# A change to a kernel

A Trainium2 kernel in raw Bass for eight cores. Each change is traced through the code before it is run; then its result is given, and at the end why.

## The kernel

This version passes the check below. Parts that the changes do not touch are left out, as marked.

~~~python
from contextlib import ExitStack
import concourse.bass as bass
from concourse import mybir
F32 = mybir.dt.float32
U8 = mybir.dt.uint8
BF16 = mybir.dt.bfloat16
ALU = mybir.AluOpType
ACT = mybir.ActivationFunctionType
AX_X = mybir.AxisListType.X
P = 128
NCORES = 8
SEQ, DM = 256, 256
T = SEQ // P
EPS = 1e-5
BANK = 512
DIN, NSTATE, TAPS, RANK = 512, 16, 4, 64
CH = DIN // P
W = CH * SEQ
PAD = TAPS - 1
ROW = PAD + SEQ + PAD
XD = RANK + 2 * NSTATE
ONES_ROW = XD
C_CONVW, C_CONVB, C_D, C_ALOG = 0, CH * TAPS, CH * TAPS + CH, CH * TAPS + 2 * CH
# ... lines 24 to 33 left out
NH, DK, LAT, ROPE = 8, 128, 32, 32
KEYW = LAT + ROPE + 1
QROW = 64
DH = 64
H1 = DM // DH
FF, LR = 1024, 64
MASKED = -1e30
PAIRS = NH // 2
QUADS = PAIRS + H1
COLS = {}
# ... lines 44 to 59 left out
GROUPS = {"head": HEAD, "inproj": INPROJ, "proj": PROJ, "context": CONTEXT, "layers": LAYERS}
# ... lines 61 to 78 left out
def carve(region, shapes):
    views, at = {}, 0
    for name, shape in shapes:
        n = columns(shape)
        view = region[0:shape[0], at:at + n]
        if len(shape) == 3:
            view = view.rearrange("p (a b) -> p a b", a=shape[1])
        elif len(shape) == 4:
            view = view.rearrange("p (a b c) -> p a b c", a=shape[1], b=shape[2])
        views[name] = view
        at += n
    return views
def chunks(ap):
# ... lines 92 to 98 stand in the diff
    decay_ready inject_ready injected scanned c_mm read_dve read_pool y_summed
    spare_mm spare_saved gate_ready gated gated_turned gated_act gated_dve k1c_mm k1c_saved v1c_saved k1c_turned k1c_t_saved outproj_mm
# ... lines 101 to 110 stand in the diff
        def sb(name, shape, dt=F32):
            return stack.enter_context(nc.sbuf_tensor(name, shape, dt))
        s = {n: stack.enter_context(nc.semaphore(n)) for n in SEMAPHORES}
        region = {g: sb(f"{g}_sb", [P, group_columns(g)]) for g in GROUPS}
        w = {}
        for g, shapes in GROUPS.items():
            w.update(carve(region[g], shapes))
        ident, cols, in_x, in_z, xp_w, dt_w, out_w = (w[n] for n in "ident cols in_x in_z xp_w dt_w out_w".split())
        lcols, ctx_sb, wk0, wv0, wq0, wq0t, wo0, wkv1 = (w[n] for n in "lcols ctx wk0 wv0 wq0 wq0t wo0 wkv1".split())
        wf, w_dq, w_kv, uq_t, uk_t, uv_t, w_o, fold_q = (w[n] for n in "wf w_dq w_kv uq_t uk_t uv_t w_o fold_q".split())
        wq1, wlkv1, wo1, u1, v1w, u2, v2w = (w[n] for n in "wq1 wlkv1 wo1 u1 v1w u2 v2w".split())
        rows = sb("rows", [P, NROWS])
        mask_u8 = sb("mask_u8", [1, SEQ], U8)
# ... lines 124 to 137 left out
        xdbl = sb("xdbl", [P, 2, SEQ])
        bt = sb("bt", [P, 2, T, 2 * NSTATE])
        b_region = sb("b_region", [P, NSTATE * SEQ])
# ... lines 141 to 154 left out
        gated = inject[:, 1, :].rearrange("p (t c k) -> p t c k", t=T, c=CH)
# ... lines 156 to 159 left out
        c_norm = sb("c_norm", [P, T, DC])
        c0_t = sb("c0_t", [P, 2, SEQ])
        c1_t = sb("c1_t", [P, 2, SEQ])
        context_kv = carve(sb("context_kv", [P, 4 * SEQ]), (("k0_t", (P, 2, SEQ)), ("v0_t", (P, 2, SEQ))))
# ... lines 164 to 170 stand in the diff
        g_sc = sb("g_sc", [P, 2])
        qb = sb("qb", [P, 2])
        kb_row = sb("kb_row", [1, SEQ])
        k1c = sb("k1c", [P, T, DM])
# ... lines 175 to 180 left out
        var = sb("var_sb", [P, T])
        rstd = sb("rstd_sb", [P, T])
        scales = sb("scales", [P, 4])
        after_soft = {**carve(soft_region, (("buv_rep", (P, NH, P)), ("k_sq", (P, T * DM)))),
# ... lines 185 to 197 stand in the diff
        ckvn = sb("ckvn", [P, T, LAT])
        v1 = sb("v1", [P, 4, DM])
        k_ss = sb("k_ss_sb", [P, 4 * T])
        ms = sb("ms_sb", [P, 2, 4 * T])
        rms = sb("rms_sb", [P, 2, 4 * T])
        q_rms = rms[:, 1, :].rearrange("p (t h) -> p t h", t=T)
        ps = stack.enter_context(nc.psum_tensor("ps", [P, 8 * BANK], F32))
        BK = [ps[:, BANK * i:BANK * (i + 1)] for i in range(8)]
        D = [ps[:, 2 * BANK * i:2 * BANK * (i + 1)] for i in range(4)]
        Y, INJECT = D[0], [D[1], D[2]]
        DT = [D[0], D[2]]
        CB, SPARE = BK[6], BK[7]
# ... lines 210 to 216 stand in the diff
        c_dram = nc.dram_tensor("c_scratch", [2, NPOOL, SEQ], F32, kind="Internal").ap()
        c_in = [[s[f"c_{way}_{g}"] for g in range(len(C_GROUPS))] for way in ("first", "second")]
        def col(name, c=0, n=P):
            at = COLS[name][0] + c
            return lcols[0:n, at:at + 1]
        def row(name, n=DM):
            return rows[:, ROWS[name]:ROWS[name] + n]
        def half(ap, h):
            return ap[:, h * BANK:(h + 1) * BANK]
# ... lines 226 to 235 left out
        def _(sp):
            sp.dma_start(x_sb[:, :, :], dram["x"].rearrange("p (t d) -> p t d", t=T)).then_inc(s["x_in"], 16)
            for g in ("head", "inproj", "proj", "context"):
                sp.dma_start(region[g][:, :], dram[g]).then_inc(s[f"{g}_in"], 16)
# ... lines 240 to 257 left out
        def _(pool):
# ... lines 259 to 324 left out
            pool.tensor_tensor(buv_rep[:, :, :], ones[:, :].unsqueeze(1).broadcast_to([P, NH, P]),
                               lcols[:, COLS["buv"][0]:COLS["buv"][0] + NH].unsqueeze(2).broadcast_to([P, NH, P]), ALU.mult).then_inc(s["buv_rep"], 1)
# ... lines 327 to 330 left out
            def add_bias(n, name):
                pool.wait_ge(s["normed"], T * n + T)
                pool.tensor_tensor(x_sb[:, :, :], x_sb[:, :, :], row(name).unsqueeze(1).broadcast_to([P, T, DM]), ALU.add).then_inc(s["x_biased"], 1)
            def rms_root(k):
                pool.wait_ge(s["ms"], k + 1)
                pool.tensor_tensor(rms[:, k, :], ms[:, k, :], half_c[:, 0:4 * T], ALU.pow).then_inc(s["rms"], 1)
# ... lines 337 to 342 left out
            inverse_root(2)
            pool.wait_ge(s["bias_folded"], 1)
            add_bias(2, "bo")
            inverse_root(3)
# ... lines 347 to 352 stand in the diff
        def _(act):
# ... lines 354 to 360 stand in the diff
                               scale=cols[:, d, C_CONVW + TAPS * c:C_CONVW + TAPS * c + 1]).then_inc(s["conv_first"], 1)
            def conv_silu(d, c):
                act.wait_ge(s["conv_sum"], d * CH + c + 1)
                act.activation(xc[d][:, c, :], xc[d][:, c, :], ACT.Silu).then_inc(s["xc_ready"], 1)
# ... lines 365 to 367 left out
            for c in range(CH):
# ... lines 369 to 376 left out
            act.activation(xdbl[0:XD, 0, :], BK[6][0:XD, 0:SEQ], ACT.Copy).then_inc(s["xdbl_saved"], 1)
# ... lines 378 to 380 left out
            def soft_exp(d, h):
                act.wait_ge(s["sp_abs"], 2 * d + h + 1)
                act.activation(half(soft[d]["exp"], h), half(soft[d]["abs"], h), ACT.Exp, scale=-1.0).then_inc(s["sp_exp"], 1)
# ... lines 384 to 406 left out
            def spare(name):
# ... lines 408 to 416 left out
                elif name in ("k0", "v0"):
                    dst, bias = {"k0": (k0_t, "bk"), "v0": (v0_t, "bv")}[name]
# ... lines 419 to 435 left out
            for step in range(STEPS):
                d, n = divmod(step, NSTATE)
                lo, hi = (1, SEQ) if d == 0 else (0, SEQ - 1)
# ... lines 439 to 448 left out
                for c in range(CH):
                    at = c * NSTATE + state_of(step)
                    if n == 0 and c % 2 == 0:
                        act.wait_ge(s["delta_ready"], 2 * d + c // 2 + 1)
                    last = act.activation(chunks(decay[step % DBUF])[:, c, lo:hi], chunks(delta[d])[:, c, lo:hi], ACT.Exp,
                                          scale=a_neg[:, d, at:at + 1])
                    if step == 0 and c % 2:
# ... lines 456 to 458 left out
                        copy(du_t[0][:, :, 2 * h * P:(2 * h + 2) * P], half(D[1], h).rearrange("p (t e) -> p t e", t=T)).then_inc(s["du_t_saved"], 1)
# ... lines 460 to 462 left out
            act.activation(tern[:, 0, :], wf.rearrange("p c n -> p (c n)"), ACT.Abs, accum_out=scales[:, 0:1]).then_inc(s["abs_done"], 1)
            spare("ternary")
            act.wait_ge(s["gated_turned"], 1)
            copy(gated[:, 0, :, :].rearrange("p c k -> p (c k)"), half(D[2], 0)).then_inc(s["gated_act"], 1)
            act.wait_ge(s["k1c_mm"], 1)
            copy(k1c[:, :, :].rearrange("p t d -> p (t d)"), SPARE)
            act.activation(c_sq[:, :], SPARE, ACT.Square).then_inc(s["k1c_saved"], 1)
            def turned(n, g=None, b=None):
                act.wait_ge(s["turned"], T * n + 1)
                if g is None:
                    act.activation(x_t[:, :, 0:P], BK[4][:, 0:2 * P].rearrange("p (c k) -> p c k", c=2), ACT.Copy).then_inc(s["turned_act"], 1)
                else:
                    act.activation(x_t[:, 0, 0:P], BK[4][:, 0:P], ACT.Identity, scale=col(g), bias=col(b))
                    act.activation(x_t[:, 1, 0:P], BK[4][:, P:2 * P], ACT.Identity, scale=col(g, 1), bias=col(b, 1)).then_inc(s["turned_act"], 1)
# ... lines 477 to 491 stand in the diff
            turned(0)
            for c in range(T):
                act.wait_ge(s["max0"], c + 1)
                act.activation(pe_[:, 0, c * SEQ:(c + 1) * SEQ], BK[c][:, 0:SEQ], ACT.Exp,
                               bias=negm[:, 0, c:c + 1], accum_out=rsum[:, c, 0:1]).then_inc(s["exp0"], 1)
            act.wait_ge(s["p0_turned"], 1)
            act.activation(p_t[:, 0, 0:SEQ], BK[6][:, 0:SEQ], ACT.Copy).then_inc(s["p0_act"], 1)
            act.wait_ge(s["k1c_mm"], 2)
            copy(v1[:, 0:2, :].rearrange("p t d -> p (t d)"), BK[4]).then_inc(s["v1c_saved"], 1)
            turned(1)
            act.wait_ge(s["k1c_turned"], 1)
            copy(k1_t[:, :, 0:SEQ], SPARE.rearrange("p (c k) -> p c k", c=2)).then_inc(s["k1c_t_saved"], 1)
            act.wait_ge(s["fold_mm"], 2)
            prod = BK[2][QROW:QROW + LAT + 1, 0:NH * (LAT + 1)].rearrange("p (h n) -> p h n", h=NH)
            act.activation(fold_v[:, :, :].rearrange("p c n -> p (c n)"), BK[6], ACT.Copy).then_inc(s["fold_saved"], 1)
            turned(2)
            act.activation(fold_q[QROW:QROW + LAT + 1, :, 0:LAT], prod[:, :, 0:LAT], ACT.Copy).then_inc(s["fold_saved"], 1)
            act.activation(fold_q[QROW:QROW + LAT + 1, :, KEYW - 1:KEYW], prod[:, :, LAT:LAT + 1], ACT.Copy).then_inc(s["fold_saved"], 1)
            act.wait_ge(s["cq_mm"], 1)
            act.activation(cq[QROW:QROW + LAT, :], BK[1][QROW:QROW + LAT, 0:SEQ], ACT.Identity,
                           bias=lcols[QROW:QROW + LAT, COLS["bdq"][0]:COLS["bdq"][0] + 1]).then_inc(s["cq_saved"], 1)
            def head_saved(q):
                act.wait_ge(s["head_mm"], q + 1)
                act.activation(qh[:, 2 * q:2 * q + 2, :], half(D[3], q % 2).rearrange("p (h n) -> p h n", h=2), ACT.Copy,
                               scale=sc_mla).then_inc(s["head_saved"], 1)
            def quad_turned(quad):
                act.wait_ge(s["p_turned"], quad + 1)
                if quad >= 2:
                    act.wait_ge(s["pv_mm"], quad - 1)
                act.activation(p_t[:, quad % 2, 0:BANK], turned_in(quad)[:, 0:BANK], ACT.Copy).then_inc(s["pt_act"], 1)
# ... lines 522 to 525 left out
            head_saved(2)
            exps(1, D[1], 4, SEQ)
            head_saved(3)
            for q in range(PAIRS):
                quad_turned(q)
                if q + 2 < PAIRS:
                    exps(q + 2, D[q % 2], 4, SEQ)
            heads_out(PAIRS)
            turned(3, "lnl_g", "lnl_b")
# ... lines 535 to 555 stand in the diff
            for i, m in enumerate(H_CHUNKS):
                act.wait_ge(s["h_mm"], i + 1)
                act.activation(h_sb[:, m, :], H_BANKS[i][:, 0:SEQ], ACT.Gelu_apprx_tanh,
                               bias=col("b1", m)).then_inc(s["gelu"], 1)
            act.wait_ge(s["qt_mm"], 1)
            act.activation(qt5[:, :], BK[2][:, SEQ:2 * SEQ], ACT.Copy).then_inc(s["qt_saved"], 1)
        @block.tensor
        def _(pe):
            def rows_times(dst, src_t, weight, lo=0, n=DM, kp=(P, P)):
# ... lines 565 to 575 left out
            spin = ones[:, :].bitcast(BF16)
            def keep_warm(n, bank):
                for _ in range(n):
                    pe.matmul(bank[:, 0:SEQ], spin[:, 0:P], spin, start=True, stop=True, skip_group_check=True)
            def turn_rows(banks, src, width=DM):
                for c in range(2):
                    n = min(P, width - c * P)
                    for t in range(T):
                        at = c * SEQ if banks[0] is banks[1] else 0
                        last = pe.transpose(banks[c][0:n, at + t * P:at + (t + 1) * P], src[:, t, c * P:c * P + n], ident[:, :])
                return last
            pe.wait_ge(s["consts"], 2)
            keep_warm(22, BK[6])
            pe.wait_ge(s["head_in"], 16)
            for c in range(2):
                for t in range(T):
                    pe.wait_ge(s["m_normed"], t + 1)
                    last = pe.transpose(BK[6 + c][:, t * P:(t + 1) * P], m_norm[:, t, c * P:(c + 1) * P], ident[:, :])
# ... lines 594 to 600 stand in the diff
                last.then_inc(s["inproj_mm"], 1)
            for t in range(T):
                for c in range(2):
                    last = pe.matmul(half(Y, t), norm_t[:, c, t * P:(t + 1) * P], in_z[:, c, :], start=c == 0, stop=c == 1)
                last.then_inc(s["z_mm"], 1)
            def x_proj(d):
                if d:
                    pe.wait_ge(s["xdbl_saved"], d)
                for c in range(CH):
                    pe.wait_ge(s["xc_ready"], d * CH + c + 1)
# ... lines 611 to 614 left out
            def b_turned(d):
# ... lines 616 to 618 left out
                for t in range(T):
                    at = (d * T + t) * 2 * NSTATE
                    last = pe.transpose(SPARE[:, at:at + 2 * NSTATE], xdbl[RANK:RANK + 2 * NSTATE, d, t * P:(t + 1) * P],
                                        ident[RANK:RANK + 2 * NSTATE, RANK:RANK + 2 * NSTATE])
                last.then_inc(s["bt_mm"], 1)
# ... lines 624 to 630 stand in the diff
                    last = dt_proj(DT[0][:, c * SEQ:(c + 1) * SEQ], 0, c)
                last.then_inc(s["dt_mm"], 1)
            b_turned(0)
# ... lines 634 to 670 left out
            def c_row(step):
# ... lines 672 to 674 left out
                at = RANK + NSTATE + state_of(step)
# ... lines 676 to 769 left out
            for t in range(T):
                tile_turned(0, t)
                for c in range(2):
                    last = pe.matmul(BK[t][:, 0:SEQ], x_t[:, c, t * P:(t + 1) * P], gq_t[:, c, :], start=False, stop=c == 1,
                                     skip_group_check=True)
# ... lines 775 to 799 left out
            for h in range(NH):
                at = h % 4 * LAT
# ... lines 802 to 804 left out
            for h in range(NH):
                at = h * (LAT + 1)
# ... lines 807 to 829 left out
            pe.wait_ge(s["bias_folded"], 1)
            for t in range(T):
# ... lines 832 to 835 left out
                if t == T - 1:
                    last_q.then_inc(s["cq_mm"], 1)
                    last.then_inc(s["kk_mm"], 1)
            def head(q):
                if q >= 2:
                    pe.wait_ge(s["head_saved"], q - 1)
                for hh in range(2):
                    last = pe.matmul(half(D[3], q % 2)[:, hh * SEQ:(hh + 1) * SEQ], fold_q[QROW:QROW + LAT + 1, 2 * q + hh, :], cq[QROW:QROW + LAT + 1, :], start=True, stop=True)
                last.then_inc(s["head_mm"], 1)
            def score(q):
                if q >= 2:
                    pe.wait_ge(s["pexp"], 4 * (q - 1))
                pe.wait_ge(s["head_saved"], q + 1)
                for c in range(T):
                    for hh in range(2):
                        at = (c * 2 + hh) * SEQ
                        last = pe.matmul(D[q % 2][:, at:at + SEQ], qh[:, 2 * q + hh, c * P:(c + 1) * P], kk[:, :], start=True, stop=True)
                    last.then_inc(s["scored"], 1)
            def turn_p(quad, n, keys):
                if turned_in(quad) is not TB:
                    pe.wait_ge(s["pexp"], quad_rows(quad))
                    keep_warm(3, turned_in(quad))
                elif quad:
# ... lines 859 to 869 stand in the diff
                    pe.wait_ge(s["head_saved"], PAIRS)
                pe.wait_ge(s["pt_dve"], q + 1)
                pe.wait_ge(s["pt_act"], q + 1)
                for kc in range(2):
                    for hh in range(2):
                        h = 2 * q + hh
                        at = h % 4 * LAT
                        last = pe.matmul(BK[6 + h // 4][at:at + LAT, 0:SEQ], ckvn[:, kc, :],
                                         p_t[:, q % 2, (hh * 2 + kc) * SEQ:(hh * 2 + kc + 1) * SEQ], start=kc == 0, stop=kc == 1)
                last.then_inc(s["pv_mm"], 1)
            def attend(turn_quad, score_quad, values_quad, n):
                for q in range(n):
                    if q + 2 < n:
                        score_quad(q + 2)
                    turn_quad(q)
                    if q:
                        values_quad(q - 1)
                values_quad(n - 1)
            def heads_out(k, weight):
                pe.wait_ge(s["o_act"], k + 1)
                pe.wait_ge(s["o_dve"], k + 1)
                for t in range(T):
                    for c in range(2):
                        last = pe.matmul(BK[2 + t][:, 0:DM], o_t[:, c, t * P:(t + 1) * P], weight[:, c, :], start=c == 0, stop=c == 1)
                    last.then_inc(s["out1_mm"], 1)
            keep_warm(2, BK[0])
            pe.wait_ge(s["cq_saved"], 1)
            pe.wait_ge(s["kones"], 3)
            pe.wait_ge(s["fold_saved"], 3)
            head(0)
            head(1)
            pe.wait_ge(s["kk_saved"], 1)
            for t in range(T):
                last = pe.transpose(BK[5][:, t * LAT:(t + 1) * LAT], kk[0:LAT, t * P:(t + 1) * P], ident[0:LAT, 0:LAT])
            last.then_inc(s["ckvn_mm"], 1)
            pe.wait_ge(s["x_added"], 3 * T)
            score(0)
            score(1)
            head(2)
            head(3)
# ... lines 910 to 918 stand in the diff
                for c in range(2):
# ... lines 920 to 956 stand in the diff
                    pe.wait_ge(s["pexp"], quad_rows(PAIRS + 3))
                pe.wait_ge(s["pt_dve"], quad + 1)
                pe.wait_ge(s["pt_act"], quad + 1)
                at = h % 2 * DH
                for kc in range(4):
# ... lines 962 to 985 stand in the diff
            keep_warm(2, BK[2])
            for t in range(T):
                tile_turned(4, t)
                for c in range(2):
                    last = pe.matmul(BK[2][:, t * P:(t + 1) * P], u1[:, c, :], x_t[:, c, t * P:(t + 1) * P], start=c == 0, stop=c == 1)
# ... lines 991 to 993 left out
            for i, m in enumerate(H_CHUNKS):
                if i == FF // P - 1:
                    pe.wait_ge(s["gelu"], 1)
                at = i % 2 * LR
                pe.matmul(H_BANKS[i][:, 0:SEQ], v1w[at:at + LR, i // 2 * P:(i // 2 + 1) * P], p5_t[at:at + LR, :],
                          start=True, stop=True).then_inc(s["h_mm"], 1)
            for i, m in enumerate(H_CHUNKS):
                if i % 2 == 0:
                    pe.wait_ge(s["gelu"], i + 2)
                at = i % 2 * LR
                last = pe.matmul(BK[2][at:at + LR, SEQ:2 * SEQ], u2[:, m, :], h_sb[:, m, :], start=i < 2, stop=i >= FF // P - 2)
            last.then_inc(s["qt_mm"], 1)
            pe.wait_ge(s["qt_saved"], 1)
            for t in range(T):
# ... lines 1008 to 1014 stand in the diff
            dve.wait_ge(s["x_in"], 16)
            for t in range(T):
                dve.bn_stats(m_stats[:, t, :], x_sb[:, t, :]).then_inc(s["m_stats"], 1)
# ... lines 1018 to 1021 left out
            dve.tensor_scalar(m_var[:, :], m_moments[:, :, 1], EPS, None, ALU.add).then_inc(s["m_var"], 1)
            dve.wait_ge(s["m_rstd"], 1)
            for t in range(T):
                dve.tensor_scalar(m_norm[:, t, :], x_sb[:, t, :], m_moments[:, t, 0:1], m_rstd[:, t:t + 1],
                                  ALU.subtract, ALU.mult).then_inc(s["m_normed"], 1)
# ... lines 1027 to 1029 left out
            def conv(d, c, pair):
                for k in range(1, TAPS):
                    at = PAD * 2 - k if d else k
# ... lines 1033 to 1040 left out
            def strip(d, k):
                at = SEQ - 1 if d else 0
# ... lines 1043 to 1079 left out
                    dve.tensor_scalar(a_neg[:, :, :], a_exp[:, :, :], -1.0, None, ALU.mult).then_inc(s["a_ready"], 1)
# ... lines 1081 to 1115 left out
            for step in range(STEPS):
# ... lines 1117 to 1122 left out
                if step == 2:
# ... lines 1124 to 1127 left out
                    dve.tensor_scalar(c_var[:, :], c_moments[:, :, 1], EPS, None, ALU.add).then_inc(s["c_var"], 1)
                    dve.tensor_scalar(g_sc[:, :], lcols[:, COLS["ln1_g"][0]:COLS["ln1_g"][0] + 2], sc_attn0, None, ALU.mult).then_inc(s["gq_scaled"], 1)
                if step == 4:
                    dve.wait_ge(s["c_rstd"], 1)
                    for t in range(T):
                        dve.tensor_scalar(c_norm[:, t, :], ctx_sb[:, t, :], c_moments[:, t, 0:1], c_rstd[:, t:t + 1],
                                          ALU.subtract, ALU.mult).then_inc(s["c_normed"], 1)
# ... lines 1135 to 1137 left out
            for t in range(T):
                k = STEPS - 1
                dve.tensor_tensor(chunks(readout[:, k % RO, :])[:, :, t * P:(t + 1) * P], chunks(state[k % HBUF])[:, :, t * P:(t + 1) * P],
                                  CB[:, t * P:(t + 1) * P].unsqueeze(1).broadcast_to([P, CH, P]), ALU.mult).then_inc(s["read_dve"], 1)
            dve.wait_ge(s["gate_ready"], 2)
            for t in range(T):
                dve.wait_ge(s["y_summed"], STEPS + t)
                dve.scalar_tensor_tensor(out=half(gated_t, t), in0=half(Y, t), scalar=0.5, in1=half(gate, t), op0=ALU.mult,
                                         op1=ALU.mult).then_inc(s["gated"], 1)
            dve.wait_ge(s["gated_turned"], 2)
            dve.tensor_copy(gated[:, 1, :, :].rearrange("p c k -> p (c k)"), half(D[2], 1)).then_inc(s["gated_dve"], 1)
            dve.memset(kk[LAT + ROPE:P, :], 0.0).then_inc(s["kones"], 1)
            dve.memset(cq[QROW + LAT:QROW + LAT + 1, :], 1.0).then_inc(s["kones"], 1)
# ... lines 1151 to 1159 stand in the diff
                twice = n in (0, 3)
                def normed(t):
                    dve.wait_ge(s["rstd"], T * n + t + 1)
                    dve.tensor_scalar(nrm[:, t, :], x_sb[:, t, :], moments[:, t, 0:1], rstd[:, t:t + 1], ALU.subtract,
                                      ALU.mult).then_inc(s["normed"], 1)
                for t in range(T):
                    if add is not None:
                        add(t)
# ... lines 1168 to 1176 left out
                    dve.tensor_scalar(var[:, t:t + 1], moments[:, t, 1:2], 1.0 + EPS if twice else 1.0, EPS * EPS if twice else EPS,
                                      ALU.mult, ALU.add).then_inc(s["var"], 1)
                normed(1)
            def adder(banks, name, done=0):
                def add(t):
                    dve.wait_ge(s[name], done + t + 1)
                    dve.tensor_tensor(x_sb[:, t, :], banks[t][:, 0:DM], x_sb[:, t, :], ALU.add).then_inc(s["x_added"], 1)
# ... lines 1184 to 1198 left out
            dve.tensor_scalar(scales[:, 1:2], scales[:, 1:2], 1.0 / (DM * DM), EPS, ALU.mult, ALU.max).then_inc(s["scale_step"], 1)
            dve.wait_ge(s["scale_step"], 1)
            dve.tensor_scalar(scales[:, 2:3], scales[:, 1:2], 0.5, None, ALU.mult).then_inc(s["scale_step"], 1)
            dve.tensor_scalar(scales[:, 3:4], scales[:, 1:2], -0.5, None, ALU.mult).then_inc(s["scale_step"], 1)
# ... lines 1203 to 1207 left out
            dve.tensor_scalar(tern[:, 1, :], flat, scales[:, 2:3], scales[:, 1:2], ALU.is_gt, ALU.mult).then_inc(s["tern_step"], 1)
            dve.tensor_scalar(tern[:, 2, :], flat, scales[:, 3:4], scales[:, 1:2], ALU.is_lt, ALU.mult).then_inc(s["tern_step"], 1)
# ... lines 1210 to 1212 left out
            dve.reciprocal(rinv[:, :, 0:1], rsum[:, :, 0:1]).then_inc(s["rinv0"], 1)
            dve.wait_ge(s["c_rms"], 1)
            k_heads = k1c[:, :, :].rearrange("p t (h d) -> p (t h) d", d=DH)
            dve.tensor_tensor(k_heads, k_heads, c_rms[:, :].unsqueeze(2).broadcast_to([P, 4 * T, DH]), ALU.mult).then_inc(s["k1c_normed"], 1)
            dve.wait_ge(s["tern_step"], 2)
            dve.tensor_tensor(flat, tern[:, 1, :], tern[:, 2, :], ALU.subtract).then_inc(s["tern_ready"], 1)
            dve.wait_ge(s["rinv0"], 1)
            dve.wait_ge(s["x_biased"], 1)
            def add_scaled(t):
                dve.wait_ge(s["out0_mm"], t + 1)
                dve.scalar_tensor_tensor(out=x_sb[:, t, :], in0=BK[2 + t][:, 0:DM], scalar=rinv[:, t, 0:1], in1=x_sb[:, t, :],
                                         op0=ALU.mult, op1=ALU.add).then_inc(s["x_added"], 1)
# ... lines 1225 to 1227 left out
            dve.wait_ge(s["fold_mm"], 3)
            dve.wait_ge(s["rows_in"], 16)
            dve.tensor_tensor(row("bo"), BK[3][:, 0:DM], row("bo"), ALU.add).then_inc(s["bias_folded"], 1)
            turned(2)
            dve.wait_ge(s["kk_mm"], 1)
            dve.wait_ge(s["kones"], 3)
            dve.tensor_scalar(kk[0:LAT + ROPE, :], BK[3][0:LAT + ROPE, 0:SEQ], col("bkv", 0, LAT + ROPE), None, ALU.add).then_inc(s["kk_saved"], 1)
# ... lines 1235 to 1262 stand in the diff
                dve.tensor_copy(o_t[:, 1, :], BK[7][:, 0:SEQ]).then_inc(s["o_dve"], 1)
            def quad_turned(quad):
                dve.wait_ge(s["p_turned"], quad + 1)
                if quad >= 2:
                    dve.wait_ge(s["pv_mm"], quad - 1)
                dve.tensor_copy(p_t[:, quad % 2, BANK:2 * BANK], turned_in(quad)[:, BANK:2 * BANK]).then_inc(s["pt_dve"], 1)
            quad_max(0, D[0], 4)
            quad_max(1, D[1], 4)
            quad_norm(0, 4, SEQ)
# ... lines 1272 to 1276 left out
            quad_norm(2, 4, SEQ)
            quad_norm(3, 4, SEQ)
            quad_turned(2)
            quad_turned(3)
            heads_summed(PAIRS)
            dve.wait_ge(s["x_biased"], 2)
            layernorm(3, adder(BK[2:4], "out1_mm"))
            turned(3, "lnl_g", "lnl_b")
            dve.wait_ge(s["k_sq"], 1)
# ... lines 1286 to 1309 stand in the diff
            heads_summed(QUADS)
            dve.wait_ge(s["x_biased"], 3)
            layernorm(4, adder(BK[2:4], "out1_mm", T))
            turned(4)
            dve.wait_ge(s["x_biased"], 4)
            add = adder(BK[4:6], "y_mm")
            for t in range(T):
                add(t)
def quad_rows(quads):
    return 4 * quads if quads <= PAIRS else 4 * PAIRS + 2 * (quads - PAIRS)
# ... lines 1320 to 1393 left out
~~~

## The check

Each version is built for the chip and then run in the instruction-level simulator with its race detector on. The run must end, and the outputs must be finite and agree with the reference within bounds. A version can fail by a data race, a semaphore race, a deadlock, NaN or inf, wrong values, a read of memory that it has not written, or a refusal by the build. The simulator fills memory that was never written with NaN and refuses most reads of bytes that still belong to an earlier tile.

## Change 1, to the kernel above

~~~diff
--- before.py
+++ after.py
@@ -92,7 +92,7 @@
     return ap.rearrange("p (c l) -> p c l", c=CH)
 SEMAPHORES = """x_in head_in inproj_in proj_in context_in layers_in rows_in mask_in
     c_first_0 c_first_1 c_first_2 c_second_0 c_second_1 c_second_2 c_stored out_stored
-    consts pads ones_row diag_ready a_exped a_ready
+    consts pads diag_ready a_exped a_ready
     m_stats m_moments m_var m_rstd m_normed m_turned norm_t_saved
     inproj_mm z_mm conv_first conv_step conv_sum xc_ready xproj_mm xdbl_saved
     bt_mm bt_saved du_turned du_t_saved dt_mm sp_abs sp_exp sp_w sp_corr sp_diff sp_ln delta_ready du_ready strip
@@ -101,10 +101,10 @@
     c_stats c_moments c_var c_rstd c_normed gq_scaled c_ss c_ms c_rms k1c_normed
     stats moments var rstd normed turned turned_act turned_dve
     score0 max0 exp0 rinv0 p0_turned p0_act p0_dve out0_mm x_biased x_added ffn0_mm
-    buv_rep fold_mm fold_saved bias_folded abs_done scale_step tern_step tern_ready mask_ready kones
-    cq_mm cq_saved kk_mm kk_saved ckvn_mm ckvn_saved head_mm head_saved scored maxed max_scaled pexp rinv p_normed p_turned
-    pt_act pt_dve pv_mm o_act o_dve out1_mm heads_made
-    k1l_mm q1_mm v1l_mm v1l_saved k_sq q_sq qss_mm k_ss ms rms k1l_normed k1l_turned q1_saved k1l_act k1l_dve
+    buv_rep fold_mm fold_saved bias_folded abs_done scale_step tern_step tern_ready head_consts kones
+    cq_mm cq_saved kk_mm kk_saved ckvn_mm ckvn_saved head_mm head_saved scored maxed max_scaled pexp rinv p_normed p_normed_pool p_turned
+    pt_act pt_dve pv_mm o_act o_dve out1_mm
+    k1l_mm q1_mm v1l_mm v1l_act v1l_dve k_sq q_sq qss_mm k_ss ms rms k1l_normed k1l_turned q1_saved k1l_act k1l_dve
     gamma_ready p5_mm p5_saved h_mm gelu qt_mm qt_saved y_mm""".split()
 def decoder_kernel(nc, dram):
     with ExitStack() as stack:
@@ -164,7 +164,7 @@
         after_diag = carve(xc_region, (("gq_t", (P, 2, SEQ)), ("vo", (P, T, DM))))
         after_inproj = carve(region["inproj"], (("k1_t", (P, 2, 2 * SEQ)),))
         du_t = [region["inproj"][:, d * W:(d + 1) * W].rearrange("p (t e) -> p t e", t=T) for d in range(2)]
-        after_xproj = carve(region["proj"], (("fold_v", (P, 2, DM)), ("q1_sq", (P, 2, SEQ)), ("mask", (P, SEQ // 2))))
+        after_xproj = carve(region["proj"], (("fold_v", (P, 2, DM)), ("q1_sq", (P, 2, SEQ)), ("mask", (P, SEQ))))
         k0_t, v0_t, gq_t, vo = context_kv["k0_t"], context_kv["v0_t"], after_diag["gq_t"], after_diag["vo"]
         k1_t, fold_v, q1_sq, mask = (after_inproj["k1_t"], *(after_xproj[n] for n in ("fold_v", "q1_sq", "mask")))
         mask_row = mask[0:1, :].bitcast(BF16)
@@ -185,13 +185,14 @@
                       **carve(soft_region[:, 3 * W:], (("tern", (P, 3, 2 * DM)), ("k_n", (P, T, DM))))}
         tern, buv_rep, k_sq, k_n = (after_soft[n] for n in "tern buv_rep k_sq k_n".split())
         after_scan = {**carve(delta_region, (("pe", (P, 2, 1024)), ("p_t", (P, 2, 1024)))),
-                      **carve(b_region, (("h", (P, FF // P, SEQ)), ("qh", (P, NH, SEQ))))}
+                      **carve(b_region, (("h", (P, FF // P, SEQ)), ("qh", (P, NH, SEQ)))),
+                      **carve(b_region[:, FF // P * SEQ:], (("pe_late", (P, 2, 1024)),))}
         after_sums = carve(ro_region, (("nrm", (P, T, DM)), ("x_t", (P, 2, SEQ)), ("cq", (P, SEQ)), ("kk", (P, SEQ)), ("o_t", (P, 2, SEQ)),
                                        ("q1_t", (P, 2, SEQ)), ("p5_t", (P, SEQ)), ("qt5", (P, SEQ))))
         nrm, x_t, cq, kk, o_t, q1_t, p5_t, qt5 = (after_sums[n] for n in "nrm x_t cq kk o_t q1_t p5_t qt5".split())
-        pe_, p_t, h_sb, qh = (after_scan[n] for n in "pe p_t h qh".split())
+        pe_, p_t, h_sb, qh, pe_late = (after_scan[n] for n in "pe p_t h qh pe_late".split())
         gamma = sb("gamma", [P, 1])
-        negm = sb("negm", [P, 2, 4])
+        negm = sb("negm", [P, H1, 4])
         rsum = sb("rsum", [P, T, NH])
         rinv = sb("rinv_sb", [P, T, NH])
         heads_01 = sb("heads_01", [P, 2])
@@ -210,7 +211,11 @@
         xpad = [BK[2 + c][:, 0:ROW] for c in range(CH)]
         TB = D[2]
         def turned_in(quad):
-            return {PAIRS - 1: D[0], QUADS - 1: D[1]}.get(quad, TB)
+            return {PAIRS - 1: D[0], PAIRS + 1: HEAD_BANKS[1], PAIRS + 3: HEAD_BANKS[3]}.get(quad, TB)
+        def pexp_of(quad):
+            return pe_[:, quad % 2, :] if quad < PAIRS + 2 else pe_late[:, quad % 2, :]
+        def negm_of(quad):
+            return negm[:, quad % 2 if quad < PAIRS else quad - PAIRS, :]
         HEAD_BANKS = (D[0], D[1], D[3], D[0])
         H_CHUNKS = [i // 2 + FF // P // 2 * (i % 2) for i in range(FF // P)]
         H_BANKS = [BK[i] for i in (0, 1, 3, 4, 5, 6, 7, 0)]
@@ -347,6 +352,12 @@
             rms_root(0)
             rms_root(1)
             add_bias(3, "bo1")
+            for head in range(H1 - 1):
+                quad = PAIRS + head
+                pool.wait_ge(s["rinv"], quad + 1)
+                for t in range(T):
+                    p_row = pexp_of(quad)[:, t * 2 * SEQ:(t + 1) * 2 * SEQ]
+                    pool.tensor_scalar(p_row, p_row, rinv[:, t, head:head + 1], 1.0, ALU.mult, ALU.mult).then_inc(s["p_normed_pool"], 1)
             inverse_root(4)
             add_bias(4, "b2")
         @block.scalar
@@ -354,7 +365,7 @@
             act.preload_act_table(ACT.Silu)
             act.wait_ge(s["m_turned"], 1)
             act.activation(norm_t[:, 0, :], BK[6][:, 0:SEQ], ACT.Copy).then_inc(s["norm_t_saved"], 1)
-            act.wait_ge(s["pads"], 2 * CH)
+            act.wait_ge(s["pads"], 2 * CH + 1)
             def conv_first(d, c):
                 at = PAD * 2 if d else 0
                 act.activation(xc[d][:, c, :], xpad[c][:, at:at + SEQ], ACT.Identity, bias=cols[:, d, C_CONVB + c:C_CONVB + c + 1],
@@ -477,15 +488,15 @@
             def exps(quad, sp, n, keys):
                 if quad >= PAIRS:
                     act.wait_ge(s["max_scaled"], quad - PAIRS + 1)
-                if quad >= 2:
+                if 2 <= quad < PAIRS + 2:
                     act.wait_ge(s["p_turned"], quad - 1)
                 for r in range(n):
                     if quad < PAIRS:
                         act.wait_ge(s["maxed"], T * quad + r // 2 + 1)
                     c, h = (r // 2, 2 * quad + r % 2) if quad < PAIRS else (r, quad - PAIRS)
                     scale = 1.0 if quad < PAIRS else q_rms[:, c, h:h + 1]
-                    act.activation(pe_[:, quad % 2, r * keys:(r + 1) * keys], sp[:, r * keys:(r + 1) * keys], ACT.Exp, scale=scale,
-                                   bias=negm[:, quad % 2, r:r + 1], accum_out=rsum[:, c, h:h + 1]).then_inc(s["pexp"], 1)
+                    act.activation(pexp_of(quad)[:, r * keys:(r + 1) * keys], sp[:, r * keys:(r + 1) * keys], ACT.Exp, scale=scale,
+                                   bias=negm_of(quad)[:, r:r + 1], accum_out=rsum[:, c, h:h + 1]).then_inc(s["pexp"], 1)
             def heads_out(quads):
                 act.wait_ge(s["pv_mm"], quads)
                 act.activation(o_t[:, 0, :], BK[6][:, 0:SEQ], ACT.Copy).then_inc(s["o_act"], 1)
@@ -535,21 +546,20 @@
             act.wait_ge(s["k1l_mm"], 1)
             act.activation(k_sq[:, :], BK[6], ACT.Square).then_inc(s["k_sq"], 1)
             act.wait_ge(s["q1_mm"], 1)
-            act.wait_ge(s["gamma_ready"], 1)
-            act.activation(q1_t[:, :, :].rearrange("p c n -> p (c n)"), BK[7], ACT.Copy, scale=gamma[:, 0:1]).then_inc(s["q1_saved"], 1)
             act.activation(q1_sq[:, :, :].rearrange("p c n -> p (c n)"), BK[7], ACT.Square).then_inc(s["q_sq"], 1)
             act.wait_ge(s["v1l_mm"], 1)
-            act.activation(v1[:, 2, :], BK[4][:, 0:DM], ACT.Copy).then_inc(s["v1l_saved"], 1)
+            act.activation(v1[:, 2, :], BK[4][:, SEQ:2 * SEQ], ACT.Copy).then_inc(s["v1l_act"], 1)
             act.wait_ge(s["k1l_turned"], 1)
             act.activation(k1_t[:, 0, SEQ:2 * SEQ], BK[4][:, 0:SEQ], ACT.Copy).then_inc(s["k1l_act"], 1)
             exps(PAIRS, HEAD_BANKS[0], 2, 2 * SEQ)
             exps(PAIRS + 1, HEAD_BANKS[1], 2, 2 * SEQ)
-            for q in range(H1):
-                quad_turned(PAIRS + q)
-                if q + 2 < H1:
-                    exps(PAIRS + q + 2, HEAD_BANKS[q + 2], 2, 2 * SEQ)
+            exps(PAIRS + 2, HEAD_BANKS[2], 2, 2 * SEQ)
+            quad_turned(PAIRS)
+            exps(PAIRS + 3, HEAD_BANKS[3], 2, 2 * SEQ)
+            for h in range(1, H1):
+                quad_turned(PAIRS + h)
+            heads_out(QUADS)
             act.preload_act_table(ACT.Gelu_apprx_tanh)
-            heads_out(QUADS)
             turned(4)
             act.wait_ge(s["p5_mm"], 1)
             act.activation(p5_t[:, :], BK[2][:, 0:SEQ], ACT.Copy).then_inc(s["p5_saved"], 1)
@@ -594,7 +604,7 @@
                 last.then_inc(s["m_turned"], 1)
             pe.wait_ge(s["inproj_in"], 16)
             pe.wait_ge(s["norm_t_saved"], 2)
-            pe.wait_ge(s["pads"], 2 * CH)
+            pe.wait_ge(s["pads"], 2 * CH + 1)
             for m in range(CH):
                 for c in range(2):
                     last = pe.matmul(xpad[m][:, PAD:PAD + SEQ], in_x[:, c, m * P:(m + 1) * P], norm_t[:, c, :], start=c == 0, stop=c == 1)
@@ -624,7 +634,6 @@
             pe.wait_ge(s["proj_in"], 16)
             x_proj(0)
             pe.wait_ge(s["xdbl_saved"], 1)
-            pe.wait_ge(s["ones_row"], 1)
             pe.wait_ge(s["gate_ready"], 2)
             for h in range(2):
                 for c in range(2 * h, 2 * h + 2):
@@ -859,11 +868,16 @@
                     pe.wait_ge(s["pt_dve"], quad)
                     pe.wait_ge(s["pt_act"], quad)
                 for r in range(n):
-                    pe.wait_ge(s["p_normed"], quad_rows(quad) + r + 1)
+                    if PAIRS <= quad < QUADS - 1:
+                        pe.wait_ge(s["p_normed_pool"], (quad - PAIRS) * n + r + 1)
+                    elif quad == QUADS - 1:
+                        pe.wait_ge(s["p_normed"], quad_rows(PAIRS) + r + 1)
+                    else:
+                        pe.wait_ge(s["p_normed"], quad_rows(quad) + r + 1)
                     c, hh = r // (n // 2), r % (n // 2)
                     for kc in range(keys // P):
                         at = (hh * (keys // P) + kc) * SEQ + c * P
-                        last = pe.transpose(turned_in(quad)[:, at:at + P], pe_[:, quad % 2, r * keys + kc * P:r * keys + (kc + 1) * P], ident[:, :])
+                        last = pe.transpose(turned_in(quad)[:, at:at + P], pexp_of(quad)[:, r * keys + kc * P:r * keys + (kc + 1) * P], ident[:, :])
                 last.then_inc(s["p_turned"], 1)
             def values(q):
                 if q == 0:
@@ -910,9 +924,23 @@
             pe.wait_ge(s["ckvn_saved"], 1)
             attend(lambda q: turn_p(q, 4, SEQ), score, values, PAIRS)
             heads_out(0, fold_v)
-            keep_warm(16, BK[4])
+            def mask_rows(heads):
+                for c in range(T):
+                    for h in heads:
+                        pe.matmul(HEAD_BANKS[h][:, c * BANK:(c + 1) * BANK], spin[0:1, 1::2], mask_row, start=True, stop=False, skip_group_check=True)
+            def score1(heads, lo, hi):
+                for c in range(T):
+                    for h in heads:
+                        at = h % 2 * DH
+                        last = pe.matmul(HEAD_BANKS[h][:, c * BANK + lo:c * BANK + hi], q1_t[at:at + DH, h // 2, c * P:(c + 1) * P],
+                                         k1_t[at:at + DH, h // 2, lo:hi], start=False, stop=True, skip_group_check=True)
+                        if hi > SEQ and c == T - 1:
+                            last.then_inc(s["scored"], 1)
+            keep_warm(14, BK[4])
+            pe.wait_ge(s["head_consts"], 2)
+            mask_rows((0, 1))
             turn(3)
-            keep_warm(2, BK[2])
+            keep_warm(2, BK[7])
             pe.wait_ge(s["x_added"], 4 * T)
             for t in range(T):
                 tile_turned(3, t)
@@ -920,37 +948,34 @@
                     last = pe.matmul(BK[6][:, t * DM:(t + 1) * DM], x_t[:, c, t * P:(t + 1) * P], wlkv1[:, c, 0:DM], start=c == 0, stop=c == 1)
             last.then_inc(s["k1l_mm"], 1)
             cols_times(BK[7], wq1, x_t).then_inc(s["q1_mm"], 1)
-            def score1(heads, keys):
-                lo = 0 if keys == "context" else SEQ
-                for c in range(T):
-                    for h in heads:
-                        at = h % 2 * DH
-                        last = pe.matmul(HEAD_BANKS[h][:, c * BANK + lo:c * BANK + lo + SEQ], q1_t[at:at + DH, h // 2, c * P:(c + 1) * P],
-                                         k1_t[at:at + DH, h // 2, lo:lo + SEQ], start=True, stop=keys == "latents", skip_group_check=True)
-                        if keys == "latents" and c == T - 1:
-                            last.then_inc(s["scored"], 1)
-                    if keys == "context":
-                        for h in heads:
-                            pe.matmul(HEAD_BANKS[h][:, c * BANK:c * BANK + SEQ], spin[0:1, 1::2], mask_row, start=False, stop=True, skip_group_check=True)
-            def latent_values(dst, t):
+            for t in range(T):
                 for c in range(2):
-                    last = pe.matmul(dst[:, 0:DM], x_t[:, c, t * P:(t + 1) * P], wlkv1[:, c, DM:2 * DM], start=c == 0, stop=c == 1)
+                    last = pe.matmul(BK[4 + t][:, SEQ:2 * SEQ], x_t[:, c, t * P:(t + 1) * P], wlkv1[:, c, DM:2 * DM], start=c == 0, stop=c == 1)
                 last.then_inc(s["v1l_mm"], 1)
-            latent_values(BK[4], 0)
+            pe.wait_ge(s["head_consts"], 4)
+            pe.wait_ge(s["q_sq"], 1)
             pe.wait_ge(s["q1_saved"], 1)
-            pe.wait_ge(s["mask_ready"], 1)
-            score1((0,), "context")
-            pe.wait_ge(s["k1l_normed"], 1)
-            pe.wait_ge(s["v1l_saved"], 1)
-            turn_rows(BK[4:6], k_n).then_inc(s["k1l_turned"], 1)
-            pe.wait_ge(s["heads_made"], 2)
-            pe.wait_ge(s["q_sq"], 1)
             for t in range(T):
                 for c in range(2):
                     at = (t * 2 + c) * 2
                     last = pe.matmul(BK[7][:, at:at + 2], q1_sq[:, c, t * P:(t + 1) * P], heads_01[:, :], start=True, stop=True)
             last.then_inc(s["qss_mm"], 1)
+            score1((0, 1), 0, SEQ)
+            pe.wait_ge(s["k1l_normed"], 1)
+            turn_rows(BK[4:6], k_n).then_inc(s["k1l_turned"], 1)
             keep_warm(2, BK[6])
+            pe.wait_ge(s["k1l_act"], 1)
+            score1((0, 1), SEQ, 2 * SEQ)
+            pe.wait_ge(s["ms"], 2)
+            pe.wait_ge(s["k1l_dve"], 1)
+            mask_rows((2,))
+            score1((2,), 0, 2 * SEQ)
+            pe.wait_ge(s["v1l_act"], 1)
+            pe.wait_ge(s["v1l_dve"], 1)
+            keep_warm(8, BK[4])
+            pe.wait_ge(s["pexp"], quad_rows(PAIRS + 1))
+            mask_rows((3,))
+            score1((3,), 0, 2 * SEQ)
             def values1(h):
                 quad = PAIRS + h
                 if h == 0:
@@ -962,24 +987,11 @@
                     last = pe.matmul(BK[6 + h // 2][at:at + DH, 0:SEQ], v1[:, kc, h * DH:(h + 1) * DH],
                                      p_t[:, quad % 2, kc * SEQ:(kc + 1) * SEQ], start=kc == 0, stop=kc == 3)
                 last.then_inc(s["pv_mm"], 1)
-            pe.wait_ge(s["k1l_act"], 1)
-            pe.wait_ge(s["k1l_dve"], 1)
-            score1((0,), "latents")
-            score1((1,), "context")
-            score1((1,), "latents")
-            latent_values(BK[4], 1)
-            def score_both(h):
-                if h == 2:
-                    pe.wait_ge(s["ms"], 2)
-                else:
-                    pe.wait_ge(s["pexp"], quad_rows(PAIRS + 1))
-                score1((h,), "context")
-                score1((h,), "latents")
-            def turn_head(h):
-                if h == 0:
-                    pe.wait_ge(s["v1l_saved"], 2)
+            for h in range(H1):
                 turn_p(PAIRS + h, 2, 2 * SEQ)
-            attend(turn_head, score_both, values1, H1)
+                if h:
+                    values1(h - 1)
+            values1(H1 - 1)
             heads_out(1, wo1)
             keep_warm(16, BK[4])
             turn(4)
@@ -1008,7 +1020,7 @@
                 pe.matmul(BK[4 + t][:, 0:DM], qt5[:, t * P:(t + 1) * P], v2w[:, :], start=True, stop=True).then_inc(s["y_mm"], 1)
         @block.vector
         def _(dve):
-            dve.memset(xdbl[ONES_ROW:ONES_ROW + 1, :, :], 1.0).then_inc(s["ones_row"], 1)
+            dve.memset(xdbl[ONES_ROW:ONES_ROW + 1, :, :], 1.0).then_inc(s["pads"], 1)
             for c in range(CH):
                 dve.memset(xpad[c][:, 0:PAD], 0.0).then_inc(s["pads"], 1)
                 dve.memset(xpad[c][:, PAD + SEQ:ROW], 0.0).then_inc(s["pads"], 1)
@@ -1151,9 +1163,10 @@
             dve.wait_ge(s["kones"], 1)
             dve.memset(kk[LAT + ROPE:KEYW, :], 1.0).then_inc(s["kones"], 1)
             dve.wait_ge(s["mask_in"], 16)
-            dve.tensor_scalar(mask_row, mask_u8[:, :], 1.0, -MASKED, ALU.subtract, ALU.mult).then_inc(s["mask_ready"], 1)
+            dve.tensor_scalar(mask_row[:, 0:SEQ], mask_u8[:, :], 1.0, -MASKED, ALU.subtract, ALU.mult).then_inc(s["head_consts"], 1)
+            dve.memset(mask_row[:, SEQ:2 * SEQ], 0.0).then_inc(s["head_consts"], 1)
             for hh in range(2):
-                dve.tensor_reduce(heads_01[:, hh:hh + 1], ident[:, hh * DH:(hh + 1) * DH], AX_X, ALU.add).then_inc(s["heads_made"], 1)
+                dve.tensor_reduce(heads_01[:, hh:hh + 1], ident[:, hh * DH:(hh + 1) * DH], AX_X, ALU.add).then_inc(s["head_consts"], 1)
             dve.scalar_tensor_tensor(out=gamma[:, :], in0=col("qn"), scalar=sc_attn1, in1=col("kn"), op0=ALU.mult,
                                      op1=ALU.mult).then_inc(s["gamma_ready"], 1)
             def layernorm(n, add=None):
@@ -1235,28 +1248,31 @@
             dve.wait_ge(s["ckvn_mm"], 1)
             dve.tensor_copy(ckvn[:, :, :].rearrange("p t d -> p (t d)"), BK[5][:, 0:T * LAT]).then_inc(s["ckvn_saved"], 1)
             def quad_max(quad, sp, n):
-                if quad >= 2:
+                if 2 <= quad < PAIRS:
                     dve.wait_ge(s["pexp"], quad_rows(quad - 1))
                 if quad < PAIRS:
                     for c in range(T):
                         dve.wait_ge(s["scored"], T * quad + c + 1)
                         rows_ = half(sp, c).rearrange("p (r k) -> p r k", k=SEQ)
-                        dve.tensor_reduce(negm[:, quad % 2, 2 * c:2 * c + 2], rows_, AX_X, ALU.max, negate=True).then_inc(s["maxed"], 1)
+                        dve.tensor_reduce(negm_of(quad)[:, 2 * c:2 * c + 2], rows_, AX_X, ALU.max, negate=True).then_inc(s["maxed"], 1)
                 else:
                     head = quad - PAIRS
                     dve.wait_ge(s["scored"], T * PAIRS + head + 1)
-                    dve.tensor_reduce(negm[:, quad % 2, 0:n], sp.rearrange("p (r k) -> p r k", r=n), AX_X, ALU.max, negate=True).then_inc(s["maxed"], 1)
+                    dve.tensor_reduce(negm_of(quad)[:, 0:n], sp.rearrange("p (r k) -> p r k", r=n), AX_X, ALU.max, negate=True).then_inc(s["maxed"], 1)
                     dve.wait_ge(s["maxed"], T * PAIRS + head + 1)
                     dve.wait_ge(s["rms"], 2)
-                    dve.tensor_tensor(negm[:, quad % 2, 0:T], negm[:, quad % 2, 0:T], q_rms[:, :, head], ALU.mult).then_inc(s["max_scaled"], 1)
-            def quad_norm(quad, n, keys):
+                    dve.tensor_tensor(negm_of(quad)[:, 0:T], negm_of(quad)[:, 0:T], q_rms[:, :, head], ALU.mult).then_inc(s["max_scaled"], 1)
+            def quad_inverse(quad):
                 lo, hi = (2 * quad, 2 * quad + 2) if quad < PAIRS else (quad - PAIRS, quad - PAIRS + 1)
                 dve.wait_ge(s["pexp"], quad_rows(quad + 1))
                 dve.reciprocal(rinv[:, :, lo:hi], rsum[:, :, lo:hi]).then_inc(s["rinv"], 1)
+                return lo
+            def quad_norm(quad, n, keys):
+                lo = quad_inverse(quad)
                 dve.wait_ge(s["rinv"], quad + 1)
                 for r in range(n):
                     c, h = r // (n // 2), lo + r % (n // 2)
-                    p_row = pe_[:, quad % 2, r * keys:(r + 1) * keys]
+                    p_row = pexp_of(quad)[:, r * keys:(r + 1) * keys]
                     dve.tensor_scalar(p_row, p_row, rinv[:, c, h:h + 1], None, ALU.mult).then_inc(s["p_normed"], 1)
             def heads_summed(quads):
                 dve.wait_ge(s["pv_mm"], quads)
@@ -1286,24 +1302,27 @@
             dve.tensor_reduce(k_ss[:, :], k_sq[:, :].rearrange("p (a d) -> p a d", d=DH), AX_X, ALU.add).then_inc(s["k_ss"], 1)
             dve.wait_ge(s["k_ss"], 1)
             dve.tensor_scalar(ms[:, 0, :], k_ss[:, :], 1.0 / DH, 1e-16, ALU.mult, ALU.max).then_inc(s["ms"], 1)
+            dve.wait_ge(s["q1_mm"], 1)
+            dve.wait_ge(s["gamma_ready"], 1)
+            dve.tensor_scalar(q1_t[:, :, :].rearrange("p c n -> p (c n)"), BK[7], gamma[:, 0:1], None, ALU.mult).then_inc(s["q1_saved"], 1)
             dve.wait_ge(s["rms"], 1)
             dve.tensor_tensor(k_n[:, :, :].rearrange("p t (h d) -> p (t h) d", d=DH), BK[6].rearrange("p (a d) -> p a d", d=DH),
                               rms[:, 0, :].unsqueeze(2).broadcast_to([P, 4 * T, DH]), ALU.mult).then_inc(s["k1l_normed"], 1)
+            dve.wait_ge(s["qss_mm"], 1)
+            dve.tensor_scalar(ms[:, 1, :], BK[7][:, 0:4 * T], 1.0 / DH, 1e-16, ALU.mult, ALU.max).then_inc(s["ms"], 1)
+            dve.wait_ge(s["v1l_mm"], 2)
+            dve.tensor_copy(v1[:, 3, :], BK[5][:, SEQ:2 * SEQ]).then_inc(s["v1l_dve"], 1)
             dve.wait_ge(s["k1l_turned"], 1)
             dve.tensor_copy(k1_t[:, 1, SEQ:2 * SEQ], BK[5][:, 0:SEQ]).then_inc(s["k1l_dve"], 1)
-            dve.wait_ge(s["qss_mm"], 1)
-            dve.tensor_scalar(ms[:, 1, :], BK[7][:, 0:4 * T], 1.0 / DH, 1e-16, ALU.mult, ALU.max).then_inc(s["ms"], 1)
             quad_max(PAIRS, HEAD_BANKS[0], 2)
             quad_max(PAIRS + 1, HEAD_BANKS[1], 2)
-            dve.wait_ge(s["v1l_mm"], 2)
-            dve.tensor_copy(v1[:, 3, :], BK[4][:, 0:DM]).then_inc(s["v1l_saved"], 1)
-            quad_norm(PAIRS, 2, 2 * SEQ)
+            quad_inverse(PAIRS)
             quad_max(PAIRS + 2, HEAD_BANKS[2], 2)
-            quad_norm(PAIRS + 1, 2, 2 * SEQ)
+            quad_inverse(PAIRS + 1)
+            quad_max(PAIRS + 3, HEAD_BANKS[3], 2)
             quad_turned(PAIRS)
-            quad_max(PAIRS + 3, HEAD_BANKS[3], 2)
+            quad_inverse(PAIRS + 2)
             quad_turned(PAIRS + 1)
-            quad_norm(PAIRS + 2, 2, 2 * SEQ)
             quad_norm(PAIRS + 3, 2, 2 * SEQ)
             quad_turned(PAIRS + 2)
             quad_turned(PAIRS + 3)
~~~

### Trace

1. The diff, hunk by hunk.
 - Semaphores: `ones_row`, `mask_ready`, `heads_made`, `v1l_saved` go; `head_consts`, `p_normed_pool`, `v1l_act`, `v1l_dve` come.
 - `mask` widens from SEQ//2 to SEQ fp32 columns. `pe_late` is carved from `b_region` behind `h`. `negm` becomes [P, H1, 4].
 - `turned_in`, `pexp_of`, `negm_of`: quads 5 and 7 turn into HEAD_BANKS[1] = D[1] and HEAD_BANKS[3] = D[0]; the other late quads use TB = D[2].
 - Pool scales the probabilities of heads 0 to 2. Act and PE wait for `pads` at 2*CH+1.
 - Act: `exps` waits change, `q1_t` moves to DVE, v1 halves split between Act and DVE, late order changes.
 - PE: mask rows first with start=True, scores accumulate onto them. The `attend` call for the late heads becomes a plain loop.
 - DVE: new order of `qss`, v1, k1, maxima, inverses and turns.

2. Carves. `b_region` has NSTATE*SEQ = 4096 columns. `h` takes 8*256 = 2048. `pe_late` starts at 2048 and takes 2048, ending at 4096 exactly. `qh` is (P, 8, 256), carved in the same call as `h`, so it occupies 2048..4095. `pe_late` aliases `qh`. Is `qh` dead? Its last reader is score(3). `exps(PAIRS+2)` follows `max_scaled` 3 on late scores, which follow score(3) on PE in order and through semaphores. `h_sb` is apart from `pe_late`. The aliasing is ordered.

3. Proj region: `fold_v` 512 + `q1_sq` 512 + `mask` 256 = 1280 columns. The region is xp_w, dt_w and out_w; out_w alone for [512,256] would be 4*256 = 1024, and xp_w 2*4*96 = 768. This fits if those shapes hold; the group definitions are left out. `mask` now reaches columns 1024..1279, where before it ended at 1151. Could that reach out_w, which is still read by outproj when DVE writes? The mask write sits after `gated_dve` on DVE, possibly before outproj matmuls finish. If xp_w (768) and dt_w (2*512 = 1024) come first, out_w starts at 1792, above 1280. The unpack order "xp_w dt_w out_w" suggests this, though the carve list is unseen.

4. `mask_row` = mask[0:1,:].bitcast(BF16) has 512 bf16 columns. The writes `mask_row[:, 0:SEQ]` and `[:, SEQ:2*SEQ]` fill it. The rhs in `mask_rows` is the 512-wide row, one bank, so N=512. lhsT `spin[0:1, 1::2]`: `ones` fp32 has high half bf16 1.0 at odd indices; 128 of them. Legal bf16 pair.

5. `head_consts`: increments by DVE are 1 and 2 (mask) and 3 and 4 (heads_01). PE waits 2 and 4. The same engine makes all four; engine completions are in order on that strict FIFO queue. Both waits hold.

6. Pads: now memset xdbl plus 8 = 9 = 2*CH+1. All by DVE. PE and Act wait 9. Who else waits on `pads`? DVE itself or others in unseen lines may; printed ones are both changed. dt_proj reads the ones row after PE has waited for 9. The `ones_row` wait is closed by that.

7. `turned_in` is a closure that reads HEAD_BANKS at call time, and HEAD_BANKS is assigned below before any call. The dict literal evaluates on every call; fine.

8. PSUM use of the mask rows. HEAD_BANKS[0] = D[0] (banks 0,1), [1] = D[1] (banks 2,3), [2] = D[3] (banks 6,7), [3] = D[0]. `mask_rows((0, 1))` is issued after `heads_out(0, fold_v)` and before `turn(3)`. `heads_out` writes BK[2+t][:, 0:DM], and `t` results in banks 2 and 3 are read by DVE in `layernorm(3, adder(BK[2:4], "out1_mm"))`. Mask row for head 1 writes D[1] = BK[2], BK[3], all 512 columns, with start=True. What orders it behind the adder's read of BK[2] and BK[3]? Between them stand `keep_warm(14, BK[4])` and `wait_ge(head_consts, 2)`, an early DVE constant. `turn(3)` comes only afterwards, and its `normed` waits would have closed it. No line waits for `x_added` 4*T until after `turn(3)`.

9. Can an earlier printed wait close it? The adder needs `out1_mm` T*0+t+1, produced by `heads_out` itself, so its read starts after these matmuls. Every wait PE performs before `mask_rows` was met before or without that read: `o_act`, `o_dve` precede the matmuls; `head_consts` 2 was met before layernorm 0. So the read is unordered with the overwrite.

10. Is the removed code the same? Before, `keep_warm(16, BK[4])` stood there and head 1 context scores came after k1l_act and so on. The wait `x_added` 4*T preceded any write to D[1]. `keep_warm(2, BK[2])` came after `turn(3)`, now BK[7]. That old line wrote BK[2][:, 0:SEQ] before the printed `x_added` wait. 
 The omitted body of `turn` does not matter to step 8, since `mask_rows((0, 1))` is issued ahead of it.

11. Numbers: DVE reads BK[2][:, 0:256] and BK[3][:, 0:256] for `x_added` 7 and 8. PE writes BK[2][:, 0:512] and BK[3][:, 0:512] on all 128 partitions. The bytes overlap. The 14 warming matmuls only spend time and carry no wait. The Trainium skill's PSUM page says to semaphore-guard PSUM by bank and quadrant, and that a TensorE write against a VectorE read in one bank raises an error. This is an unordered pair.

12. Second place: v1 latents. PE writes BK[4+t][:, SEQ:2*SEQ]; Act reads BK[4][:, 256:512] into v1[:, 2, :], and DVE reads BK[5][:, 256:512]. Then `turn_rows(BK[4:6], k_n)` writes [:, 0:256] of the same banks after `k1l_normed` only. The old `v1l_saved` wait before it is gone; `v1l_act`/`v1l_dve` are awaited only after `score1((2,), ...)`. On DVE the v1 copy is issued after the `k1l_normed` instruction, so it can run while PE transposes into BK[5]. The bytes are disjoint, the bank is the same, and nothing orders them: another bank conflict candidate.

13. Late order. Pool head 0 waits `rinv` 5, from `quad_inverse(PAIRS)` after pexp 18. PE `turn_p(4)` waits `p_normed_pool` 1 and 2. Head 3 waits `p_normed` 16+r+1, since only quads 0 to 3 and 7 increment it: 17 and 18. Score 3 waits pexp 20, from Act heads 0 and 1, ahead of all turns. No cycle appears.

14. `quad_norm(7)` waits `rinv` 8; reciprocals count 4 + 4 = 8. `q1_saved` by DVE follows `gamma_ready` 1 and `q1_mm`. Act squares BK[7] while DVE reads BK[7] for `q1_t`: both wait `q1_mm` and neither waits for the other, formerly both on Act. That is a third unordered same-bank pair, of two readers, which the same page counts as a collision.

15. Weighing. The build seems clean and no count is short. The earliest fault met is step 8: an overwrite of BK[2:4] that nothing orders against DVE's residual read, present on every schedule as a missing edge, whatever the 14 matmuls do to timing. Should timing favour it, values would stay right, but the race detector should still report it. Steps 12 and 14 add bank conflicts. The forecast is a data race around `mask_rows((0, 1))`.

Verdict before the run: it fails with a data race (chance of passing: 6 in 100).

### Result

The version failed with a data race.

~~~text
PsumBankConflict: PSUM bank conflict (core 0): PE WRITE(ps) and the earlier DVE READ(ps) both use PSUM bank 2, partitions 0-31, and nothing orders them: the earlier instruction is DVE instruction #215 and engine PE is only synchronized with DVE instructions through #214.
Prior Instruction I-2514 : DVE TensorTensor wait:S[out1_mm]>=1 out=[dt.float32@x_sb_set:[[512, 128], [1, 256]]] in=[dt.float32@ps_set+1024:[[4096, 128], [1, 256]], dt.float32@x_sb_set:[[512, 128], [1, 256]]] op=AluOpType.add  update:S[x_added]++1
Current Instruction I-1815 :  PE Matmult out=[dt.float32@ps_set+1024:[[4096, 128], [1, 512]]] in=[dt.bfloat16@proj_sb_set+2048:[[3584, 1], [1, 512]], dt.bfloat16@ones_set+1:[[256, 1], [2, 128]]] start_tensor_calc=True stop_tensor_calc=False tile_size=(32, 128) tile_position=(0, 0) 
~~~

## Trying a fix

Step 8: DVE #215 is the `out1_mm` add reading bank 2; PE's N=512 mask matmul overwrites it, synchronized only through #214. `mask_rows((1,))` belongs behind `x_added` 4 * T. Steps 12 and 14 get waits; `turn_p` warms D[1] and D[0] one quad of `pexp` too early.

~~~diff
--- before.py
+++ after.py
@@ -863,5 +863,5 @@
             def turn_p(quad, n, keys):
                 if turned_in(quad) is not TB:
-                    pe.wait_ge(s["pexp"], quad_rows(quad))
+                    pe.wait_ge(s["pexp"], quad_rows(quad + (quad >= PAIRS)))
                     keep_warm(3, turned_in(quad))
                 elif quad:
@@ -939,8 +939,9 @@
             keep_warm(14, BK[4])
             pe.wait_ge(s["head_consts"], 2)
-            mask_rows((0, 1))
+            mask_rows((0,))
             turn(3)
             keep_warm(2, BK[7])
             pe.wait_ge(s["x_added"], 4 * T)
+            mask_rows((1,))
             for t in range(T):
                 tile_turned(3, t)
@@ -963,4 +964,6 @@
             score1((0, 1), 0, SEQ)
             pe.wait_ge(s["k1l_normed"], 1)
+            pe.wait_ge(s["v1l_act"], 1)
+            pe.wait_ge(s["v1l_dve"], 1)
             turn_rows(BK[4:6], k_n).then_inc(s["k1l_turned"], 1)
             keep_warm(2, BK[6])
@@ -971,6 +974,4 @@
             mask_rows((2,))
             score1((2,), 0, 2 * SEQ)
-            pe.wait_ge(s["v1l_act"], 1)
-            pe.wait_ge(s["v1l_dve"], 1)
             keep_warm(8, BK[4])
             pe.wait_ge(s["pexp"], quad_rows(PAIRS + 1))
@@ -1304,4 +1305,5 @@
             dve.tensor_scalar(ms[:, 0, :], k_ss[:, :], 1.0 / DH, 1e-16, ALU.mult, ALU.max).then_inc(s["ms"], 1)
             dve.wait_ge(s["q1_mm"], 1)
+            dve.wait_ge(s["q_sq"], 1)
             dve.wait_ge(s["gamma_ready"], 1)
             dve.tensor_scalar(q1_t[:, :, :].rearrange("p c n -> p (c n)"), BK[7], gamma[:, 0:1], None, ALU.mult).then_inc(s["q1_saved"], 1)
~~~

Both residual adds now precede head 1's mask matmuls. The value copies precede the transposes into BK[4:6], Act leaves BK[7] before DVE reads it, and warming waits for `pexp` 20 at quad 5 and 24 at quad 7. Every added wait has its producer ahead of it: `v1l_dve` needs only `qss_mm`, issued earlier, and `q_sq` waits on nothing from DVE. The left-out lines remain the risk. Chance of passing: 84 in 100.

The patched version passed the check.

The pass confirms that the patch cures the reported race: head 1's mask matmuls now follow `x_added` 8. No run tested the other hunks alone, and the patched version was not run on a chip. It gives up head 1's early mask rows and the overlap of the two BK[7] reads. "`v1l_dve` needs only `qss_mm`" is false: DVE also waits for `v1l_mm` 2 there, and earlier for `rms` 1. "`q_sq` waits on nothing from DVE" is false: `q1_mm` follows PE's `x_added` wait. That `turn_p` warmed D[0] too early is false too. `turn_p(6)` already waits for `pt_act` 6, which Act gives in `quad_turned(PAIRS + 1)`, after `exps(PAIRS + 3, ...)`. Only the wait for quad 5 adds a missing order; the one for quad 7 adds none.

## Why change 1 failed

The Trainium skill's PSUM page gives the rule: order accesses by bank and quadrant. A TensorE write against a VectorE read there raises `PSUM_COLLISION` and can return wrong data. A chip can be harmed (not run). Before the change, head 1's scores followed the `x_added` wait; `keep_warm(2, BK[2])` came earlier, likely protected inside `turn(3)`, whose body is left out.

The trace in hindsight. Steps 8 and 9 decided it, and the message confirms them.

Step 1 lists "v1 halves split between Act and DVE" as a change, but the old code already copied `v1[:, 2, :]` on Act and `v1[:, 3, :]` on DVE; what changed are the semaphores, the PSUM columns they read and, for the DVE copy, the bank (`BK[5]`, before `BK[4]`) and its place in DVE's order. Step 10 is false at "preceded any write to D[1]": the old `keep_warm(2, BK[2])` wrote bank 2 before that wait. Step 13 is false at "Score 3 waits pexp 20": `quad_rows(PAIRS + 1)` is 16 + 2 = 18, head 0 only. It also missed that `turn_p(5)` warms D[1] after pexp 18 while head 1's exps may still read it; the patched version waits for 20.

Step 3 rested on left-out shapes. The message gives a row of 3584 bf16, which is 1792 fp32 columns, with the mask at 1024. A region of 1792 columns leaves no room for an `out_w` that starts at 1792, so the layout that step 3 supposed does not hold; where `out_w` lies is in left-out lines.

The faults of steps 12 and 14 hold by the code, though no run showed them; the patched version lacks both, with the v1 waits before `turn_rows` and DVE's read of BK[7] behind `q_sq`.

To carry over. When a PSUM write is moved earlier on PE, name the last DVE or Act access to each bank it covers and find the PE wait, direct or through other engines, that cannot be met before that access has completed. Warming matmuls and waits on constants made earlier do not give that order.
